# A change to a kernel

A Trainium2 kernel in Tile. Each change is traced through the code before it is run; then its result is given, and at the end why.

## The inputs

The reference program's inputs, by name, type and shape:

~~~text
L0_attn_x: float32 [2, 2048, 256]
L0_attn_Wq: float32 [256, 256]
L0_attn_bq: float32 [256]
L0_attn_Wk: float32 [256, 256]
L0_attn_bk: float32 [256]
L0_attn_Wv: float32 [256, 256]
L0_attn_bv: float32 [256]
L0_attn_Wo: float32 [256, 256]
L0_attn_bo: float32 [256]
L0_attn_rel_bias: float32 [32, 16]
L0_attn_W1: float32 [256, 256]
L0_attn_b1: float32 [256]
L0_attn_W2: float32 [256, 256]
L0_attn_b2: float32 [256]
L0_ffn_q_node_w: float32 [15, 256]
L0_ffn_q_node_b: float32 [15]
L0_ffn_q_w1: float32 [16, 256, 64]
L0_ffn_q_b1: float32 [16, 64]
L0_ffn_q_w2: float32 [16, 64, 256]
L0_ffn_q_b2: float32 [16, 256]
L0_ffn_k_node_w: float32 [15, 256]
L0_ffn_k_node_b: float32 [15]
L0_ffn_k_w1: float32 [16, 256, 64]
L0_ffn_k_b1: float32 [16, 64]
L0_ffn_k_w2: float32 [16, 64, 256]
L0_ffn_k_b2: float32 [16, 256]
L0_ffn_v_node_w: float32 [15, 256]
L0_ffn_v_node_b: float32 [15]
L0_ffn_v_w1: float32 [16, 256, 64]
L0_ffn_v_b1: float32 [16, 64]
L0_ffn_v_w2: float32 [16, 64, 256]
L0_ffn_v_b2: float32 [16, 256]
~~~

## The kernel

This version passes the check below. Parts that the changes do not touch are left out, as marked.

~~~python
from contextlib import ExitStack, nullcontext
import numpy as np
import concourse.bass as bass
from concourse import mybir
F32 = mybir.dt.float32
F32R = mybir.dt.float32r
BF = mybir.dt.bfloat16
U32 = mybir.dt.uint32
AF = mybir.ActivationFunctionType
ALU = mybir.AluOpType
AX = mybir.AxisListType
DRAM = bass.MemoryType.DRAM
PSUM = bass.MemoryType.PSUM
P = 128
S = 2048
D = 256
NB = 16
NF = 3
NL = 16
NN = 15
TS = 64
NT = 48
NOV = NT - NL
SL = NT * TS
NU = NT // 4
W1C = 132
WC = W1C + D
WB = 4
VA = 17
FK, FV, FQ = 0, 1, 2
LEAD = 3
NWARM = 16
VT = 14.3
SA = ((2.5, 5.5), (5.5, 9), (9, 13.5))
SC = ((6, 8.6), (8.6, 11.4), (11.4, 14.1))
ORDER = ((FK, FV, FQ), (FK, FQ, FV))
class Net:
    def __init__(self, tc, ctx, I, out):
        self.tc, self.nc, self.I, self.out = tc, tc.nc, I, out
        pool = lambda n, b, **k: ctx.enter_context(tc.tile_pool(name=n, bufs=b, **k))
        self.const = pool("const", 1)
        self.sb = pool("sb", 2)
        self.ps = pool("ps", 2, space=PSUM)
        self.dr = pool("dr", 1, space=DRAM)
        self.st = [dict() for _ in range(2)]
        self.gates, self.wdma = [], None
        dd = lambda n, s, dt=F32: self.dr.tile(s, dt, name=n)
# ... lines 48 to 54 left out
    def at(self, t):
        self.tc.cur_priority = int(t)
    def k4(self, name):
        return self.sb.tile([P, 1024], F32, name=name, tag="k4", bufs=22)
    def psT(self, name="psT", tag="A"):
        if tag == "M":
            return self.psM(name)[:, :512]
        return self.ps.tile([P, 512], F32, name=name, tag="A", bufs=4)
    def psM(self, name="psM"):
        return self.ps.tile([P, 1024], F32, name=name, tag="M", bufs=2)
    def prob(self):
        k = self.bign % 6 * 1024
        self.bign += 1
        return self.big[:, k : k + 1024]
    def row(self, name, shape=(P, D)):
        return self.sb.tile(list(shape), F32, name=name, tag="row", bufs=10)
    def setup(self):
        nc, I, c = self.nc, self.I, self.const
        def load(name, shape, src, eng=None):
            t = c.tile(shape, F32, name=name)
            (eng or nc.sync).dma_start(t, src)
            return t
        self.ident = load("ident", [P, P], I["ident"])
        self.nwT = load("nwT", [P, 2, NF * NN], I["node_wT"].rearrange("(c p) n -> p c n", p=P))
        nb = load("nb", [P, NF * NN], I["node_b"].broadcast_to((P, NF * NN)))
        self.nnb = c.tile([P, NF * NN], F32, name="nnb")
        nc.vector.tensor_scalar(self.nnb, nb, -1.0, None, ALU.mult)
        self.iot = load("iot", [P, 64], I["iot"])
        tri32 = load("tri32", [P, P], I["tri"])
        self.tri = c.tile([P, P], BF, name="trib")
        nc.vector.tensor_copy(self.tri, tri32)
        self.onesb = c.tile([P, P], BF, name="onesb")
        nc.vector.memset(self.onesb, 1.0)
        warm = self.row("warm").bitcast(BF)
        nc.vector.memset(warm, 0.0)
        ps = self.psT("warm")
        for k in range(NWARM):
            nc.tensor.matmul(ps, warm[:, :P], warm, start=True, stop=True)
        self.wbase = load("wbase", [P, NF * NOV], I["wbase"])
        self.ilts = load("ilts", [P, NF * NL], I["ilts"])
        self.mhalf = c.tile([P, 16], F32, name="mhalf")
        nc.vector.memset(self.mhalf, -0.5)
        self.hid = []
        for k in range(4):
            h = c.tile([P, P], F32, name=f"hid{k}")
            nc.vector.memset(h[64:P, :], 0.0)
            nc.vector.memset(h[64:65, :], 1.0)
            self.hid.append(h)
        self.hidn = 0
        self.wb = []
        for k in range(WB):
            w = c.tile([P, 2, WC], F32, name=f"wb{k}")
            nc.gpsimd.memset(w[64:P, :, W1C:], 0.0)
            self.wb.append(w)
        self.big = c.tile([P, NL * WC], F32, name="big")
        self.wr = self.big.rearrange("p (l d) -> p l d", l=NL)
        self.bign = 0
        for k in range(0, NL, 4):
            nc.gpsimd.memset(self.wr[64:P, k : k + 4, W1C:], 0.0)
        self.wn = 0
        self.XS = [self.dr.tile([SL, D], F32, name=f"xs{k}") for k in range(3)]
        self.YS = [[self.dr.tile([SL, D], F32, name=f"ys{b}{f}") for f in range(NF)] for b in range(2)]
        self.qka = [None] * 3
    def zero_slots(self, k):
        nc = self.nc
        if k == 0:
            self.zero = self.row("zero")
            nc.gpsimd.memset(self.zero, 0.0)
        x = self.XS[k].rearrange("(a p) d -> p a d", p=P)
        m = 8
        for a in range(0, SL // P, m):
            nc.sync.dma_start(x[:, a : a + m], self.zero[:, None, :].broadcast_to((P, m, D)))
    def late_setup(self):
        nc, I, c = self.nc, self.I, self.const
        def load(name, shape, src):
            t = c.tile(shape, F32, name=name)
            nc.sync.dma_start(t, src)
            return t
        ch = "(c p) n -> p c n"
        self.WqT = load("WqT", [P, 2, D], I["WqT"].rearrange(ch, p=P))
        self.WkT = load("WkT", [P, 2, D], I["WkT"].rearrange(ch, p=P))
        self.WvT = load("WvT", [P, 2, D], I["WvT"].rearrange(ch, p=P))
        self.WoT = load("WoT", [P, 2, D], I["WoT"].rearrange(ch, p=P))
        self.bqk = load("bqk", [P, 2, 2], I["bqk"].rearrange("w (c p) -> p w c", p=P))
        self.bv = load("bv", [P, D], I["bv"].broadcast_to((P, D)))
        self.bo = load("bo", [P, D], I["bo"].broadcast_to((P, D)))
        self.b12 = load("b2", [P, D], I["b2"].broadcast_to((P, D)))
        self.rb = load("rb", [P, 2, 16], I["rb2"].broadcast_to((P, 2, 16)))
        self.far = load("far", [P, 2, P], I["farm"])
        ones = c.tile([P, 16], F32, name="ones")
        nc.vector.memset(ones, 1.0)
        zeros = c.tile([P, 16], F32, name="zeros")
        nc.vector.memset(zeros, 0.0)
        self.zrow = self.dr.tile([1, S], F32, name="zrow")
        nc.sync.dma_start(self.zrow.rearrange("o (p a) -> (o p) a", p=P), zeros)
        self.one = self.dr.tile([1, S], F32, name="oned")
        nc.sync.dma_start(self.one.rearrange("o (p a) -> (o p) a", p=P), ones)
        self.w12 = self.sb.tile([P, 4, D], F32, name="w12", tag="h4", bufs=1)
        w1, w2 = self.w12[:, 0:2], self.w12[:, 2:4]
        self.b1 = b1 = self.sb.tile([P, 2], F32, name="b1", tag="b1", bufs=1)
# ... lines 155 to 158 left out
        self.W12 = c.tile([P, 2, D], F32, name="W12")
        for m in range(2):
            ps = self.psT("psw", "bg")
            for k in range(2):
                nc.tensor.matmul(ps[:, :D], w1[:, k, m * P : (m + 1) * P], w2[:, k, :], start=k == 0, stop=k == 1)
            nc.vector.tensor_copy(self.W12[:, m, :], ps[:, :D])
            yield
        ps = self.psT("psw", "bg")
        for k in range(2):
            nc.tensor.matmul(ps[:, :D], b1[:, k : k + 1].broadcast_to((P, P)), w2[:, k, :], start=k == 0, stop=k == 1)
        nc.vector.tensor_tensor(self.b12, ps[:, :D], self.b12, ALU.add)
        yield
    def behind(self):
        return self.tc.issue_after(self.wdma.ins) if self.wdma else nullcontext()
    def pool(self, m):
        if self.gates:
            self.gates[1] = m.ins
    def stats(self, x, mv):
        st = self.sb.tile([P, 6], F32, name="bnst", tag="bnst", bufs=3)
        self.nc.vector.bn_stats(st, x)
        self.nc.vector.bn_aggr(mv, st)
    def rstd(self, mv, n, eps):
        r = self.sb.tile([P, n], F32, name="rstd", tag=f"rstd{n}", bufs=5)
        v = self.sb.tile([P, n], F32, name="veps", tag=f"veps{n}", bufs=5)
        self.nc.vector.tensor_scalar(v, mv, eps, None, ALU.add)
        self.pool(self.nc.gpsimd.tensor_tensor(r, v, self.mhalf[:, :n], ALU.pow))
        return r
    def route_load(self, b, g, src):
        st = self.st[b]
        xt = self.k4("xn").rearrange("p (i d) -> p i d", i=4)
        st.setdefault("xn", [None] * 4)[g] = xt
        with self.behind():
            self.nc.sync.dma_start(xt, src[g * 512 : (g + 1) * 512].rearrange("(i p) d -> p i d", p=P))
    def layer_norm(self, x, mv, r, share):
        nc = self.nc
        for i in range(4):
            if i == 3 and share == "act":
                nm = self.sb.tile([P, 1], F32, name="nmean", tag="nmean", bufs=5)
                nc.vector.tensor_scalar(nm, mv[:, i, 0:1], -1.0, None, ALU.mult)
                nc.scalar.activation(x[:, i], x[:, i], AF.Identity, bias=nm)
                nc.scalar.activation(x[:, i], x[:, i], AF.Copy, scale=r[:, i : i + 1])
                continue
            (nc.gpsimd if i == 3 and share else nc.vector).tensor_scalar(
                x[:, i], x[:, i], mv[:, i, 0:1], r[:, i : i + 1], ALU.subtract, ALU.mult
            )
            if i < 2:
                yield
    def route_group(self, b, g, tag="bg", share=True):
        nc = self.nc
        st = self.st[b]
        if g == 0:
            st["bits"] = self.sb.tile([P, NB, NF * NN], BF, name="bits", tag="bits", bufs=1)
        xt = st["xn"][g]
        mv = self.sb.tile([P, 4, 2], F32, name="mv", tag="mv4", bufs=5)
# ... lines 213 to 217 left out
        yield
        yield from self.layer_norm(xt, mv, r, share)
        xT = self.k4("xT").rearrange("p (c t) -> p c t", c=2)
        for c in range(2):
            yield
            pt = self.psT("ptr", tag)
            for i in range(4):
                nc.tensor.transpose(pt[:, i * P : (i + 1) * P], xt[:, i, c * P : (c + 1) * P], self.ident)
            nc.scalar.copy(xT[:, c, :], pt)
        yield
        sc = self.psT("psc", "bg")
        for i in range(4):
            for c in range(2):
                nc.tensor.matmul(
                    sc[:, i * 64 : i * 64 + NF * NN], xT[:, c, i * P : (i + 1) * P], self.nwT[:, c, :],
                    start=c == 0, stop=c == 1,
                )
        nc.vector.tensor_tensor(
            st["bits"][:, 4 * g : 4 * g + 4, :],
            sc[:, :256].rearrange("p (i n) -> p i n", i=4)[:, :, : NF * NN],
            self.nnb[:, None, :].broadcast_to((P, 4, NF * NN)),
            ALU.is_ge,
        )
    def route_sort(self, b, f0=0, f1=NF):
        nc, v = self.nc, self.nc.vector
        st = self.st[b]
        n = f1 - f0
        G = NB * n
        bits = st["bits"].rearrange("p i (f n) -> p i f n", f=NF)[:, :, f0:f1]
        def shape(t, s):
            k = "abc"[: len(s) - 1]
            pat = "p (%s) -> p %s" % (" ".join(k), " ".join(k))
            return t[:, : int(np.prod(s[1:]))].rearrange(pat, **dict(zip(k, s[1:])))
        def T(name, s, dt=F32, bufs=1):
            m = int(np.prod(s[1:])) * NF // n
            return shape(self.sb.tile([P, m], dt, name=name, tag=name, bufs=bufs), s)
        def R(n, s):
            return shape(self.k4(n), s)
        cur = None
        for lev in range(4):
            w = 1 << lev
            nx = T(f"oh{lev}", [P, G, 2 * w], BF)
            n4 = nx.rearrange("p (i f) (w t) -> p i f w t", f=n, t=2)
            bl = bits[:, :, :, w - 1 : 2 * w - 1]
            if lev == 0:
                v.tensor_copy(n4[:, :, :, :, 1], bl)
                v.tensor_scalar(n4[:, :, :, :, 0], bl, -1.0, 1.0, ALU.mult, ALU.add)
            else:
                c4 = cur.rearrange("p (i f) w -> p i f w", f=n)
                v.tensor_tensor(n4[:, :, :, :, 1], c4, bl, ALU.mult)
                v.tensor_tensor(n4[:, :, :, :, 0], c4, n4[:, :, :, :, 1], ALU.subtract)
            cur = nx
            yield
        oh = cur.rearrange("p g l -> p (g l)")
        W = n * NL
        e01 = self.k4("ex").bitcast(BF)
        e01 = [e01[:, 1024 * k : 1024 * k + NB * W] for k in range(2)]
        ex = e01[0]
        v.memset(ex[:, :W], 0.0)
        v.tensor_copy(ex[:, W:], oh[:, : (NB - 1) * W])
        for k in range(4):
            s = W << k
            e2 = e01[(k + 1) % 2]
            v.tensor_copy(e2[:, :s], ex[:, :s])
            v.tensor_tensor(e2[:, s:], ex[:, s:], ex[:, : NB * W - s], ALU.add)
            ex = e2
            yield
        rk = R("rk", [P, NB, W])
        for lo in (0, NB * W // 2):
            ps = self.psT("psr", "bg")
            hi = lo + NB * W // 2
            nc.tensor.matmul(ps[:, : NB * W // 2], self.tri, oh[:, lo:hi], start=True, stop=False)
            nc.tensor.matmul(ps[:, : NB * W // 2], self.onesb, ex[:, lo:hi], start=False, stop=True)
            nc.scalar.copy(rk.rearrange("p i w -> p (i w)")[:, lo:hi], ps[:, : NB * W // 2])
            yield
        psn = self.psT("psn", "bg")
        nc.tensor.matmul(psn[:, :W], self.onesb, ex[:, (NB - 1) * W :], start=True, stop=False)
        nc.tensor.matmul(psn[:, :W], self.onesb, oh[:, (NB - 1) * W :], start=False, stop=True)
        yield
        cnt = T("cnt", [P, W])
        v.tensor_copy(cnt, psn[:, :W])
        yield
        il = self.iot[:, 16:32]
        v.tensor_scalar(cnt, cnt, -(TS + 1) / 2, 1 / TS, ALU.add, ALU.mult)
        v.tensor_scalar(cnt, cnt, 12582912.0, None, ALU.add)
        oc = T("oc", [P, n, NL])
        v.tensor_scalar(oc.rearrange("p f l -> p (f l)"), cnt, -12582912.0, 0.0, ALU.add, ALU.max)
        yield
        inc = T("inc0", [P, n, NL])
        v.tensor_copy(inc, oc)
        for k in range(4):
            s = 1 << k
            i2 = T(f"inc{(k + 1) % 2}", [P, n, NL])
            v.tensor_copy(i2[:, :, :s], inc[:, :, :s])
            v.tensor_tensor(i2[:, :, s:], inc[:, :, s:], inc[:, :, : NL - s], ALU.add)
            inc = i2
        yield
        gl = T("gl", [P, n, NL])
        v.tensor_tensor(gl, inc, oc, ALU.subtract)
        v.tensor_tensor(gl, gl, il[:, None, :].broadcast_to((P, n, NL)), ALU.subtract)
        v.tensor_scalar(gl, gl, NL - 1.0, float(TS), ALU.add, ALU.mult)
        glx = gl.rearrange("p f l -> p (f l)")[:, None, :].broadcast_to((P, NB, W))
        yield
        t1 = R("t1", [P, NB, W])
        v.scalar_tensor_tensor(t1, rk, float(TS), glx, ALU.is_ge, ALU.mult)
        yield
        v.tensor_tensor(rk, rk, self.ilts[:, None, :W].broadcast_to((P, NB, W)), ALU.add)
        yield
        v.tensor_tensor(t1, t1, rk, ALU.add)
        yield
        v.tensor_tensor(t1.rearrange("p i w -> p (i w)"), t1.rearrange("p i w -> p (i w)"), oh, ALU.mult)
        yield
        sl = T("sl", [P, G])
        v.tensor_reduce(sl, t1.rearrange("p i (f l) -> p (i f) l", f=n), AX.X, ALU.add)
        pos = T("pos", [P, NB, n], U32, 4)
        v.tensor_copy(pos.rearrange("p i f -> p (i f)"), sl)
        for f in range(f0, f1):
            st["pos", f] = pos[:, :, f - f0 : f - f0 + 1]
        for f in range(f0, f1):
            st["ph", f] = st.get(("ph", f), 0) + 1
        yield
        lf = T("lf", [P, n * NOV])
        for f in range(n):
            le = R("le", [P, NOV, NL])
            v.tensor_tensor(
                le, inc[:, f : f + 1, :].broadcast_to((P, NOV, NL)),
                self.iot[:, 16 : 16 + NOV].unsqueeze(2).broadcast_to((P, NOV, NL)), ALU.is_le,
            )
            yield
            v.tensor_reduce(lf[:, f * NOV : (f + 1) * NOV], le, AX.X, ALU.add)
            yield
        v.tensor_scalar(lf, lf, NL - 1.0, None, ALU.min)
        v.tensor_tensor(lf, lf, self.wbase[:, f0 * NOV : f1 * NOV], ALU.add)
        wix = T("wix", [P, n * NOV // 4], U32, 4)
        l4 = lf.rearrange("p (a e) -> p e a", e=4)
        l2 = T("lf2", [P, 2, n * NOV // 4])
        for e in range(2):
            v.scalar_tensor_tensor(l2[:, e], l4[:, 2 * e + 1], 64.0, l4[:, 2 * e], ALU.mult, ALU.add)
        v.scalar_tensor_tensor(wix, l2[:, 1], 4096.0, l2[:, 0], ALU.mult, ALU.add)
        for f in range(f0, f1):
            st["wix", f] = wix[:, (f - f0) * NOV // 4 : (f - f0 + 1) * NOV // 4]
    def xs(self, b, f):
        return self.XS[ORDER[b].index(f)]
    def scatter(self, b, f, i):
        tc, st = self.tc, self.st[b]
        ws = st.setdefault(("ws", f, st["ph", f]), [])
        with ExitStack() as after:
            for g in self.gates + [m.ins for m in ws[:1]]:
                after.enter_context(tc.issue_after(g))
            m = self.nc.gpsimd.indirect_dma_start(
                out=self.xs(b, f), out_offset=bass.IndirectOffsetOnAxis(ap=st["pos", f][:, i], axis=0),
                in_=st["xn"][i // 4][:, i % 4], in_offset=None,
            )
# ... lines 371 to 374 left out
    def leaves(self, f, k):
        wt, ls, l0 = self.I["wt"], slice(k, k + 4), f * NL + k
        self.nc.sync.dma_start(self.wr[:, ls, :W1C], wt[l0 : l0 + 4, :, :W1C].rearrange("t p d -> p t d"))
        self.wdma = self.nc.sync.dma_start(self.wr[0:65, ls, W1C:], wt[l0 : l0 + 4, :65, W1C:].rearrange("t p d -> p t d"))
    def mlp(self, b, f, u, tags=("bg", "bg", "bg"), here=False):
        nc, st = self.nc, self.st[b]
        rows = slice(4 * u * TS, 4 * (u + 1) * TS)
        xs = self.sb.tile([P, 2, D], F32, name="xs", tag="xs", bufs=3)
        ld = nc.sync.dma_start(xs, self.xs(b, f)[rows].rearrange("(j p) d -> p j d", p=P))
        for m in st["ws", f, st["ph", f]]:
            info = mybir.DependencyInfo(mybir.DependencyClass.Sync, mybir.DependencyReason.DATA)
            self.tc.add_manual_dep(ld.ins, m.ins.name, info, reason="rows of every scatter")
        wt, ws, wn = self.I["wt"], [], self.wn
        for j in range(2):
            t = 4 * u + 2 * j
            if here and t < NL:
                ws.append(self.wr[:, t : t + 2])
                continue
            w = self.wb[self.wn % WB]
            self.wn += 1
            ws.append(w)
            if t < NL:
                l0 = f * NL + t
                nc.sync.dma_start(w[:, :, :W1C], wt[l0 : l0 + 2, :, :W1C].rearrange("t p d -> p t d"))
                self.wdma = nc.sync.dma_start(w[0:65, :, W1C:], wt[l0 : l0 + 2, :65, W1C:].rearrange("t p d -> p t d"))
                continue
            if j == 0:
                c = u - NL // 4
            if here and j == 0:
                lw = nc.vector.value_load(st["wix", f][0:1, c : c + 1], min_val=0, max_val=64**4 - 1)
# ... lines 405 to 407 left out
            for k in range(2):
                e = 2 * j + k
                l = lw // 64**e if e else lw
                if here:
                    nc.vector.tensor_copy(w[:, k], self.big[:, bass.ds(l % NL * WC, WC)])
                    continue
                l = l % 64 if e < 3 else l
                self.wdma = nc.sync.dma_start(w[:, k], wt[bass.ds(l, 1)].rearrange("t p d -> p (t d)"))
        yield
        pt = self.psT("pxt", tags[0])
        for j in range(2):
            for c in range(2):
                m = 2 * j + c
                nc.tensor.transpose(pt[:, m * P : (m + 1) * P], xs[:, j, c * P : (c + 1) * P], self.ident)
        xT = self.sb.tile([P, 512], F32, name="mxT", tag="mxT", bufs=2)
        nc.scalar.copy(xT, pt)
        yield
        p1 = self.psT("p1", tags[1])
        for j in range(2):
            for c in range(2):
                for k in range(2):
                    m = (4 * j + 2 * c + k) * TS
                    nc.tensor.matmul(
                        p1[64 * k : 64 * k + 64, j * TS : (j + 1) * TS], ws[j][:, k, c * 64 : c * 64 + 64], xT[:, m : m + TS],
                        start=c == 0, stop=c == 1,
                    )
        hs = [self.hid[(self.hidn + k) % 4] for k in range(2)]
        self.hidn += 2
        for j in range(2):
            for k in range(2):
                q, js = slice(64 * k, 64 * k + 64), slice(j * TS, (j + 1) * TS)
                nc.scalar.activation(hs[k][0:64, js], p1[q, js], AF.Relu, bias=ws[j][q, k, P : P + 1])
        yield
        assert self.wn - wn <= WB, "weights overwritten before their use"
        p2 = self.psT("p2", tags[2])
        for j in range(2):
            for k in range(2):
                nc.tensor.matmul(
                    p2[64 * k : 64 * k + 64, j * D : (j + 1) * D], hs[k][:, j * TS : (j + 1) * TS], ws[j][:, k, W1C:],
                    start=True, stop=True,
                )
        y = self.sb.tile([P, 2, D], F32, name="y", tag="ys", bufs=2)
        nc.scalar.copy(y.rearrange("p j d -> p (j d)"), p2)
        nc.sync.dma_start(self.YS[b][f][rows].rearrange("(j p) d -> p j d", p=P), y)
    def ungather(self, b, f, i, t):
        with ExitStack() as after:
            for g in self.gates:
                after.enter_context(self.tc.issue_after(g))
            self.gathered = self.nc.gpsimd.indirect_dma_start(
                out=t, out_offset=None, in_=self.YS[b][f],
                in_offset=bass.IndirectOffsetOnAxis(ap=self.st[b]["pos", f][:, i], axis=0),
            )
    def ffn_kst(self, b, i):
        st = self.st[b]
        if i % 4 == 0:
            st["kst", i // 4] = self.k4("kst").rearrange("p (i d) -> p i d", i=4)
        self.ungather(b, FK, i, st["kst", i // 4][:, i % 4])
    def ffn_k(self, b, i0):
        nc, st = self.nc, self.st[b]
        j = i0 // 4
        if i0 % 4 == 0:
            for n in ("kh", "kl"):
                st[n, j] = self.k4(n).bitcast(F32R).rearrange("p (c k) -> p c k", c=2)
        pt = self.psT("pkt")
        p4 = pt.rearrange("p (c i t) -> p c i t", c=2, i=2)
        for k in range(2):
# ... lines 474 to 477 left out
        kh, kl = st["kh", j][:, :, ks], st["kl", j][:, :, ks]
        nc.scalar.copy(kh, p3)
        nc.vector.tensor_tensor(kl, p3, kh.bitcast(F32), ALU.subtract)
    def ffn_vst(self, b, i):
        st = self.st[b]
        if i % 4 == 0:
            st["vst", i // 4] = self.k4("vst").rearrange("p (i d) -> p i d", i=4)
        self.ungather(b, FV, i, st["vst", i // 4][:, i % 4])
    def ffn_v(self, b, i):
        nc, st = self.nc, self.st[b]
        j = i // 4
        if i % 4 == 0:
            for n in ("vh", "vl"):
                st[n, j] = self.k4(n).bitcast(F32R).rearrange("p (i d) -> p i d", i=4)
        if ("vst", j) in st:
            vr = st["vst", j][:, i % 4]
# ... lines 494 to 498 left out
        vh, vl = st["vh", j][:, i % 4], st["vl", j][:, i % 4]
        nc.scalar.copy(vh, vr)
        nc.vector.tensor_tensor(vl, vr, vh.bitcast(F32), ALU.subtract)
    def ffn_s(self, b, i):
        nc, st = self.nc, self.st[b]
        qr = self.row("qr")
        self.ungather(b, FQ, i, qr)
        yield
        pt = self.psT("pqt", "A")
        for c in range(2):
            nc.tensor.transpose(pt[:, c * P : (c + 1) * P], qr[:, c * P : (c + 1) * P], self.ident)
        qh = self.sb.tile([P, 2, P], F32R, name="qh", tag="qh", bufs=2)
        ql = self.sb.tile([P, 2, P], F32R, name="ql", tag="ql", bufs=2)
        p3 = pt[:, :256].rearrange("p (c k) -> p c k", c=2)
        nc.scalar.copy(qh, p3)
        nc.vector.tensor_tensor(ql, p3, qh.bitcast(F32), ALU.subtract)
        terms = [(qh, c, r) for c in range(2) for r in ("kh", "kl")] + [(ql, c, "kh") for c in range(2)]
        m2 = self.sb.tile([P, 2], F32, name="m2", tag="m2", bufs=2)
        sh = []
        for h in range(2):
            yield
            ps = self.psM("s")
            for n, (q, c, r) in enumerate(terms):
                if n == 3:
                    yield
                for k in range(2):
# ... lines 525 to 527 left out
                    )
            nc.vector.tensor_reduce(m2[:, h : h + 1], ps, AX.X, ALU.max)
            sh.append(ps)
        nm = self.sb.tile([P, 1], F32, name="nm", tag="nm", bufs=2)
        nc.vector.tensor_reduce(nm, m2, AX.X, ALU.max)
        nc.vector.tensor_scalar(nm, nm, -1.0 / 16, None, ALU.mult)
        yield
        z2 = self.sb.tile([P, 2], F32, name="z2", tag="z2", bufs=3)
# ... lines 536 to 542 left out
    def ffn_o(self, b, i, src, dst):
        nc, st = self.nc, self.st[b]
# ... lines 545 to 548 left out
        def tr(g):
            tp = self.psT("ppt", "A")
            for k in range(4):
                kb = 4 * g + k
                nc.tensor.transpose(tp[:, k * P : (k + 1) * P], pr[kb // 8][:, kb % 8 * P : (kb % 8 + 1) * P], self.ident)
            ph = self.sb.tile([P, 512], F32R, name="ph", tag="ph", bufs=3)
            pl = self.sb.tile([P, 512], F32R, name="pl", tag="pl", bufs=3)
            nc.scalar.copy(ph, tp)
            nc.vector.tensor_tensor(pl, tp, ph.bitcast(F32), ALU.subtract)
            return ph, pl
        def mm(g, ph, pl):
            for k in range(4):
                kb = 4 * g + k
                for n, (p, r) in enumerate(((ph, "vh"), (ph, "vl"), (pl, "vh"))):
                    nc.tensor.matmul(
                        acc[:, :D], p[:, k * P : (k + 1) * P], st[r, g][:, k, :],
                        start=kb == 0 and n == 0, stop=kb == 15 and n == 2,
                    )
# ... lines 567 to 569 left out
        yield
        acc = self.psT("oacc", "A")
        mm(0, *a[0])
        yield
# ... lines 574 to 580 left out
        z = self.sb.tile([P, 1], F32, name="z", tag="z", bufs=2)
        nc.vector.tensor_reduce(z, z2, AX.X, ALU.add)
        nc.vector.tensor_scalar(z, z, 2.0, None, ALU.mult)
        nc.vector.reciprocal(z, z)
        o = self.row("o")
        nc.vector.scalar_tensor_tensor(o, acc[:, :D], z, xr, ALU.mult, ALU.add)
        nc.sync.dma_start(dst[i * P : (i + 1) * P], o)
    def mid_prep(self, b, g):
        nc = self.nc
        h = self.sb.tile([P, 4, D], F32, name="h", tag="h4", bufs=1)
        nc.sync.dma_start(h, self.X1[b][g * 512 : (g + 1) * 512].rearrange("(i p) d -> p i d", p=P))
        yield
        mv = self.sb.tile([P, 4, 2], F32, name="mv", tag="mv4", bufs=5)
# ... lines 594 to 598 left out
        yield
        yield from self.layer_norm(h, mv, r, False)
        hT = self.k4("hT").rearrange("p (c t) -> p c t", c=2)
        for c in range(2):
            yield
            pt = self.psT("pht", "bg")
            for i in range(4):
                nc.tensor.transpose(pt[:, i * P : (i + 1) * P], h[:, i, c * P : (c + 1) * P], self.ident)
            nc.scalar.copy(hT[:, c, :], pt)
        yield
        for i in range(4):
            nc.gpsimd.tensor_tensor(h[:, i], h[:, i], self.bo, ALU.add)
        nc.sync.dma_start(self.H[b][g * 512 : (g + 1) * 512].rearrange("(i p) d -> p i d", p=P), h)
        for w, (wt, dst) in enumerate(((self.WqT, self.QD), (self.WkT, self.KD))):
            for m in range(2):
                ps = self.psT("pqk", "bg")
                for c in range(2):
                    nc.tensor.matmul(ps, wt[:, c, m * P : (m + 1) * P], hT[:, c, :], start=c == 0, stop=c == 1)
                hi = self.sb.tile([P, 512], F32R, name="qhi", tag="xs", bufs=3)
                lo = self.sb.tile([P, 512], F32R, name="qlo", tag="ys", bufs=2)
                bias = self.bqk[:, w, m : m + 1]
                nc.scalar.activation(hi, ps, AF.Identity, bias=bias)
                nc.vector.scalar_tensor_tensor(lo, ps, bias, hi.bitcast(F32), ALU.add, ALU.subtract)
                rows = slice(m * P, (m + 1) * P)
                nc.sync.dma_start(dst[b][0, rows, g * 512 : (g + 1) * 512], hi.bitcast(F32))
                nc.sync.dma_start(dst[b][1, rows, g * 512 : (g + 1) * 512], lo.bitcast(F32))
                yield
        for i in range(4):
            ps = self.psT("pv", "bg")
            for c in range(2):
                nc.tensor.matmul(ps[:, :D], hT[:, c, i * P : (i + 1) * P], self.WvT[:, c, :], start=c == 0, stop=c == 1)
            va = self.sb.tile([P, NB, VA], F32, name="va", tag="va", bufs=2)
# ... lines 631 to 638 left out
    def head_load(self, b, h, parts=2):
        nc, st = self.nc, self.st[b]
        v = self.sb.tile([P, NB * VA + 16], F32, name="vv", tag="vv", bufs=3)
# ... lines 642 to 644 left out
        sl = (b * NB + h) % 3
# ... lines 646 to 666 left out
        st["mx", h] = self.sb.tile([P, NB, 4], F32, name="mx", tag="mx", bufs=3)[:, :, :parts]
    def head_max(self, b, h, u):
        nc, st = self.nc, self.st[b]
# ... lines 670 to 673 left out
        ps = self.psM("pmx") if w == 2 else self.psT("pmx")
# ... lines 675 to 681 left out
    def head_shift(self, b, h):
        nc, st = self.nc, self.st[b]
        qka = st["q", h]
        m = self.sb.tile([P, NB], F32, name="m16", tag="m16", bufs=2)
# ... lines 686 to 689 left out
        mr = self.sb.tile([NB, P], F32R, name="mr", tag="mr", bufs=2)
        nc.scalar.activation(mr, pm[:NB, :P], AF.Copy, scale=-1.0)
        for e in range(2):
            nc.sync.dma_start(
                qka[e][48:49].bitcast(F32).rearrange("o (c t) -> o c t", c=8), mr[8 * e : 8 * e + 8].bitcast(F32)
            )
    def head_exp(self, b, h, kb, wide=False):
        nc, st = self.nc, self.st[b]
        qka = st["q", h]
# ... lines 699 to 714 left out
    def head_pv(self, b, h, kb):
        nc, st = self.nc, self.st[b]
        if kb == 0:
            st["pacc", h] = self.psT("pacc", "A")
        acc = st["pacc", h]
        pt = st.pop(("pt", h, kb))
        for j in range(4):
            nc.tensor.matmul(
                acc[32 * j : 32 * j + 32, :], st["vv", h][:, kb * VA : kb * VA + 32],
                pt[j // 2][:, j % 2 * 512 : j % 2 * 512 + 512],
                start=kb == 0, stop=kb == NB - 1, tile_position=(0, 32 * j),
            )
    def head_bias(self, b, h):
        nc, st = self.nc, self.st[b]
        tb = self.sb.tile([P, 3, P], F32, name="tb", tag="tb", bufs=2)
# ... lines 730 to 737 left out
        ps = self.psT("pnb", "bg")
# ... lines 739 to 747 left out
        sv = self.sb.tile([P, 2, 16], F32, name="sv", tag="sv", bufs=2)
# ... lines 749 to 756 left out
        fs = self.sb.tile([P, 16], F32, name="fs", tag="fs", bufs=2)
        nc.vector.tensor_copy(fs, pf[:, :16])
        st["fs", h] = fs
    def head_out(self, b, h):
        nc, st, v = self.nc, self.st[b], self.nc.vector
        row = self.row
        tok = slice(h * P, (h + 1) * P)
        ac = self.sb.tile([P, 512], F32, name="ac", tag="mxT", bufs=2)
# ... lines 765 to 780 left out
        rz = self.sb.tile([P, 4, 4, 1], F32, name="rz", tag="rz", bufs=2)
# ... lines 782 to 788 left out
        for x, y, wt, nm in ((a, hb, self.WoT, "pwo"), (hb, nb, self.W12, "pw12")):
# ... lines 790 to 802 left out
            mv = self.sb.tile([P, 2], F32, name="mv1", tag="mv1", bufs=2)
            self.stats(a, mv)
            r = self.sb.tile([P, 1], F32, name="r1", tag="r1", bufs=2)
# ... lines 806 to 810 left out
class Plan:
    def __init__(self):
        self.steps, self.n = [], 0
    def add(self, t, f):
        self.steps.append((t, len(self.steps), f))
        self.n = -1
    def spread(self, fs, t0, t1):
        for k, f in enumerate(fs):
            self.add(t0 + (t1 - t0) * k / len(fs), f)
    def gen(self, g, ts):
        for t in ts:
            self.add(t, lambda: next(g, None))
    def run(self, pos):
        if self.n < 0:
            self.steps.sort(key=lambda p: p[:2])
            self.n = 0
        while self.n < len(self.steps) and self.steps[self.n][0] <= pos:
            self.steps[self.n][2]()
            self.n += 1
    def flush(self):
        self.run(float("inf"))
def line(t0, t1, n):
    return [t0 + (t1 - t0) * k / n for k in range(n)]
def build(tc, I, out):
    with ExitStack() as ctx:
# ... lines 836 to 839 left out
        def scatters(b, f):
            return [lambda i=i: n.scatter(b, f, i) for i in range(NB)]
        def route(p, b, g, t, d=1):
            p.gen(n.route_group(b, g, share=p is not pc), [t + d * x for x in (0, 0.07, 0.14, 0.21, 0.4, 0.47, 0.54, 0.75, 0.82, 0.95)])
        def prep(p, b, g, t, d=1):
            ts = (0, 0.3, 0.36, 0.42, 0.48, 0.66, 0.73, 0.8, 1.08, 1.16, 1.25, 1.33, 1.41, 1.49, 1.56, 1.63, 1.7, 1.8)
            p.gen(n.mid_prep(b, g), [t + d * x for x in ts])
        def sort(p, b, t0, t1, f0=0, f1=NF):
            p.gen(n.route_sort(b, f0, f1), [t0 + (t1 - t0) * (k + 2 * (k > 7) + (k > 10)) / 27 for k in range(24 + 2 * (f1 - f0))])
        def mlps(p, b, spans):
            ends = []
            for f, (t0, t1) in zip(ORDER[b], spans):
                d = (t1 - t0) / NU
                for u in range(NU):
                    t = t0 + u * d
                    ld = max([t - 1.95 * d] + [e + 1e-4 for e in ends[-2:-1]])
                    p.gen(n.mlp(b, f, u), [ld, max(ld, t - 1.4 * d), max(ld, t - 0.7 * d), t])
                    ends.append(t)
        def stage(blocks, plan, hooks):
            N = len(blocks)
            o = [n.ffn_o(b, i, src, dst) for b, i, src, dst in blocks]
            s = [n.ffn_s(b, i) for b, i, _, _ in blocks]
            pos = [0.0]
            def go(k, part, g, cost):
                next(g, None)
                pos[0] += cost
                for f in hooks.get((k, part), ()):
                    f()
                plan.run(pos[0])
            none = iter(())
            S = lambda k: s[k] if k < N else none
# ... lines 871 to 884 left out
            def loop():
                for k in range(N):
                    pos[0] = float(k)
                    go(k, "S0a", S(k + 2), 0.105)
                    go(k, "tr1", o[k], 0.035)
# ... lines 890 to 905 left out
        def values(b, j):
            return [lambda i=i: n.ffn_v(b, i) for i in range(4 * j, 4 * j + 4)]
        def keys(b):
            return [lambda i=i: n.ffn_k(b, i) for i in range(0, NB, 2)]
        def change(p):
            k = keys(1)
            p.spread([lambda i=i: n.ffn_kst(1, i) for i in range(NB)], 9.5, 13)
            p.spread([lambda i=i: n.ffn_vst(1, i) for i in range(8)], VT, VT + 0.7)
            p.spread([lambda i=i: n.ffn_vst(1, i) for i in range(8, NB)], max(14.6, VT + 0.7), VT + 1.4)
            for j, t in enumerate((15.7, 15.85, 16.1, 16.3)):
                p.spread(values(1, j), t, t + 0.1)
            return {(13, "mm3"): k[0:4], (14, "S0a"): k[4:6], (14, "tr1"): k[6:8]}
        plan = Plan()
        put = plan.add
        def sroute(b, t0, t1, t2):
            for g in range(4):
                gg = n.route_group(b, g, "A", "act")
                put(t0 + (t1 - t0) * g / 4, lambda gg=gg: list(gg))
            if b:
                put(t2, lambda: list(n.route_sort(b)))
                return
            k, qv = n.route_sort(b, 0, 1), n.route_sort(b, 1, NF)
            for j, g in enumerate((k, qv)):
                put(t2 + j, lambda g=g: [next(g, None) for _ in range(23)])
                put(t2 + 2, lambda g=g: list(g))
        def xload(b, src, gs=range(4)):
            for g in gs:
                n.route_load(b, g, src)
# ... lines 934 to 943 left out
        for j, f in enumerate(ORDER[0]):
            plan.spread([lambda f=f, k=k: n.leaves(f, k) for k in range(0, NL, 4)], 52 + 45 * j if j else 5.5, 52 + 45 * j + 0.5 if j else 6)
            dt = 45 / NU
            for u in range(NU):
                g = n.mlp(0, f, u, ("M", "A", "A"), True)
                t = 52 + 45 * j + u * dt
                plan.gen(g, [max(52 + 45 * j, t - 0.9 * dt)] + [t + k * dt / 3 for k in range(3)])
        put(1.5, lambda: xload(1, xin[1]))
        sroute(1, 14, 20, 104)
# ... lines 953 to 959 left out
        with manual():
# ... lines 961 to 970 left out
            NH = len(seq)
# ... lines 972 to 1006 left out
                def do_max():
                    if s + 1 < NH:
                        f = next(maxs[s + 1], None) or (s + 2 < NH and next(maxs[s + 2], None))
                        if f:
                            f()
# ... lines 1012 to 1046 left out
            sort(pc, 1, 2.8, 4, 0, 1)
            sort(pc, 1, 4, 6, 1, NF)
            for f, t in zip(ORDER[1], (4, 6, 7.8)):
                pc.spread(scatters(1, f), t, t + 1.2)
# ... lines 1051 to 1053 left out
_BT = (8, 12, 16, 23, 32, 46, 64, 91)
def _bucket(n):
    m = abs(n)
    r = m if m < 8 else 7 + sum(m >= t for t in _BT)
    return min(r, 15) + (16 if n < 0 else 0)
def host(inputs):
    a = {k: np.ascontiguousarray(v) for k, v in inputs.items()}
    A = lambda n: a["L0_attn_" + n]
    Fn = lambda p, n: a[f"L0_ffn_{p}_{n}"]
    f32 = np.float32
    order = ("k", "v", "q")
    I = {}
    I["x"] = A("x").reshape(2 * S, D)
    I["node_wT"] = np.concatenate([Fn(p, "node_w") for p in order], 0).T
    I["node_b"] = np.concatenate([Fn(p, "node_b") for p in order], 0)[None]
    wt = np.zeros((64 // NL, NL, P, WC), f32)
    for f, p in enumerate(order):
        w1, b1, w2, b2 = (Fn(p, n) for n in ("w1", "b1", "w2", "b2"))
        wt[f, :, :, 0:64] = w1[:, :P]
        wt[f, :, :, 64:128] = w1[:, P:]
        wt[f, :, :64, 128] = b1
        wt[f, :, 64:, 128] = b1
        wt[f, :, :64, W1C:] = w2
        wt[f, :, 64, W1C:] = b2
    I["wt"] = wt.reshape(64, P, WC)
    for n in ("Wq", "Wk", "Wv", "Wo"):
        I[n + "T"] = A(n).T
    I["W1"] = A("W1")
    I["W2T"] = A("W2").T
    I["bqk"] = np.stack([A("bq"), A("bk")])
    for n in ("bv", "bo", "b1", "b2"):
        I[n] = A(n)[None]
    rb = A("rel_bias")
    I["rb2"] = np.stack([rb[31], rb[15]])[None]
    kp, dl, qp = np.meshgrid(np.arange(P), np.arange(-1, 2), np.arange(P), indexing="ij")
    bk = np.vectorize(_bucket)(kp + 128 * dl - qp)
    I["toep"] = np.moveaxis(rb[bk], -1, 0)
    tt = np.arange(P) // 8
    dt = tt[None, :] - tt[:, None]
    I["farm"] = np.stack([dt >= 2, dt <= -2], 1).astype(f32)
    I["ident"] = np.eye(P, dtype=f32)
    I["tri"] = np.triu(np.ones((P, P), f32), 1)
    io = np.zeros((P, 64), f32)
    io[:, 16 : 16 + NOV] = np.arange(NOV)
    I["iot"] = io
    I["wbase"] = np.tile(NL * np.repeat(np.arange(NF), NOV), (P, 1)).astype(f32)
    I["ilts"] = np.tile(float(TS) * np.arange(NL), (P, NF)).astype(f32)
    return {k: np.ascontiguousarray(v) for k, v in I.items()}
def kernel(**inputs):
    import concourse.bacc as _bacc
    import concourse.tile as _tile
    from concourse.bass_utils import run_bass_kernel_spmd as _run
    nc = _bacc.Bacc("TRN2", target_bir_lowering=False, num_devices=1)
    arrays = host(inputs)
    I = {n: nc.dram_tensor(n, v.shape, mybir.dt.from_np(v.dtype), kind="ExternalInput").ap() for n, v in arrays.items()}
    out = nc.dram_tensor("out", (2 * S, D), F32, kind="ExternalOutput").ap()
    with _tile.TileContext(nc, schedule_with_timeline_sim=True) as tc:
        build(tc, I, out)
    r = _run(nc, [arrays], core_ids=[0])
    return np.asarray(r.results[0]["out"]).reshape(2, S, D)
~~~

## The check

Each version is built for the chip and then run in the instruction-level simulator with its race detector on. The run must end, and the outputs must be finite and agree with the reference within bounds. A version can fail by a data race, a semaphore race, a deadlock, NaN or inf, wrong values, a read of memory that it has not written, or a refusal by the build. The simulator fills memory that was never written with NaN and refuses most reads of bytes that still belong to an earlier tile. Tile gives a tile its slot at its first write; tiles of one tag take their slots in the order in which the code first writes them, while other ready work may be reordered; a deadlock over slots is found when the kernel is built. The race detector takes semaphore waits and drains, with what follows from them, as order. Queue order serves between TensorE's matmuls and transposes, except in the row-tile case below; on another engine it does not order a compute instruction's write after an earlier compute instruction's read, whatever the distance. It also counts as data races, when nothing orders them, two engines on one PSUM bank and 32-partition quadrant, reads included; two matmuls from different row tiles of one tiling mode into one bank and quadrant; and two Pool instructions in which different Q7 cores both read or both write the same 16 partitions, the cores being counted from each operand's start partition. A wait on an engine's compute instruction covers its earlier compute instructions. Most reads of SBUF or PSUM bytes last written under another tensor's name are refused, padding included.

## Change 1, to the kernel above

~~~diff
--- before.py
+++ after.py
@@ -92,6 +92,11 @@
             nc.tensor.matmul(ps, warm[:, :P], warm, start=True, stop=True)
         self.wbase = load("wbase", [P, NF * NOV], I["wbase"])
         self.ilts = load("ilts", [P, NF * NL], I["ilts"])
+        self.ilg = load("ilg", [P, NL], I["ilg"])
+        self.lmask = load("lmask", [P, NF * (NL + 1)], I["lmask"])
+        self.smask = c.tile([P, NL * NB], BF, name="smask")
+        nc.gpsimd.memset(self.smask, 1.0)
+        nc.gpsimd.memset(self.smask.rearrange("p (w i) -> p w i", i=NB)[:, :, 0:1], 0.0)
         self.mhalf = c.tile([P, 16], F32, name="mhalf")
         nc.vector.memset(self.mhalf, -0.5)
         self.hid = []
@@ -242,7 +247,6 @@
         nc, v = self.nc, self.nc.vector
         st = self.st[b]
         n = f1 - f0
-        G = NB * n
         bits = st["bits"].rearrange("p i (f n) -> p i f n", f=NF)[:, :, f0:f1]
         def shape(t, s):
             k = "abc"[: len(s) - 1]
@@ -256,83 +260,76 @@
         cur = None
         for lev in range(4):
             w = 1 << lev
-            nx = T(f"oh{lev}", [P, G, 2 * w], BF)
-            n4 = nx.rearrange("p (i f) (w t) -> p i f w t", f=n, t=2)
-            bl = bits[:, :, :, w - 1 : 2 * w - 1]
+            nx = T(f"oh{lev}", [P, n, 2 * w * NB], BF)
+            n4 = nx.rearrange("p f (w t i) -> p f w t i", w=w, t=2)
+            bl = bits[:, :, :, w - 1 : 2 * w - 1].rearrange("p i f w -> p f w i")
             if lev == 0:
-                v.tensor_copy(n4[:, :, :, :, 1], bl)
-                v.tensor_scalar(n4[:, :, :, :, 0], bl, -1.0, 1.0, ALU.mult, ALU.add)
+                v.tensor_copy(n4[:, :, :, 1], bl)
+                v.tensor_scalar(n4[:, :, :, 0], bl, -1.0, 1.0, ALU.mult, ALU.add)
             else:
-                c4 = cur.rearrange("p (i f) w -> p i f w", f=n)
-                v.tensor_tensor(n4[:, :, :, :, 1], c4, bl, ALU.mult)
-                v.tensor_tensor(n4[:, :, :, :, 0], c4, n4[:, :, :, :, 1], ALU.subtract)
+                c4 = cur.rearrange("p f (w i) -> p f w i", w=w)
+                v.tensor_tensor(n4[:, :, :, 1], c4, bl, ALU.mult)
+                v.tensor_tensor(n4[:, :, :, 0], c4, n4[:, :, :, 1], ALU.subtract)
             cur = nx
             yield
-        oh = cur.rearrange("p g l -> p (g l)")
         W = n * NL
-        e01 = self.k4("ex").bitcast(BF)
-        e01 = [e01[:, 1024 * k : 1024 * k + NB * W] for k in range(2)]
-        ex = e01[0]
-        v.memset(ex[:, :W], 0.0)
-        v.tensor_copy(ex[:, W:], oh[:, : (NB - 1) * W])
-        for k in range(4):
-            s = W << k
-            e2 = e01[(k + 1) % 2]
-            v.tensor_copy(e2[:, :s], ex[:, :s])
-            v.tensor_tensor(e2[:, s:], ex[:, s:], ex[:, : NB * W - s], ALU.add)
-            ex = e2
-            yield
-        rk = R("rk", [P, NB, W])
-        for lo in (0, NB * W // 2):
+        N = W * NB
+        oh = cur.rearrange("p f l -> p (f l)")
+        k4 = self.k4("ex").bitcast(BF)
+        ex, m1 = k4[:, :N], k4[:, 1024 : 1024 + N]
+        M = NL * NB
+        v.memset(ex.rearrange("p (f m) -> p f m", f=n)[:, :, 0:1], 0.0)
+        for lo in range(0, N, M):
+            hi = lo + M - 1
+            v.tensor_tensor_scan(ex[:, lo + 1 : hi + 1], oh[:, lo:hi], self.smask[:, 1:], 0.0, ALU.add, ALU.mult)
+            yield
+        last = lambda t: t.rearrange("p (w i) -> p w i", i=NB)[:, :, NB - 1]
+        psn = self.psT("psn", "bg")
+        nc.tensor.matmul(psn[:, :W], self.onesb, last(ex), start=True, stop=False)
+        nc.tensor.matmul(psn[:, :W], self.onesb, last(oh), start=False, stop=True)
+        yield
+        rk = R("rk", [P, W, NB])
+        rkf = rk.rearrange("p w i -> p (w i)")
+        for lo in range(0, N, 512):
             ps = self.psT("psr", "bg")
-            hi = lo + NB * W // 2
-            nc.tensor.matmul(ps[:, : NB * W // 2], self.tri, oh[:, lo:hi], start=True, stop=False)
-            nc.tensor.matmul(ps[:, : NB * W // 2], self.onesb, ex[:, lo:hi], start=False, stop=True)
-            nc.scalar.copy(rk.rearrange("p i w -> p (i w)")[:, lo:hi], ps[:, : NB * W // 2])
-            yield
-        psn = self.psT("psn", "bg")
-        nc.tensor.matmul(psn[:, :W], self.onesb, ex[:, (NB - 1) * W :], start=True, stop=False)
-        nc.tensor.matmul(psn[:, :W], self.onesb, oh[:, (NB - 1) * W :], start=False, stop=True)
-        yield
+            m = min(512, N - lo)
+            nc.tensor.matmul(ps[:, :m], self.tri, oh[:, lo : lo + m], start=True, stop=False)
+            nc.tensor.matmul(ps[:, :m], self.onesb, ex[:, lo : lo + m], start=False, stop=True)
+            nc.scalar.copy(rkf[:, lo : lo + m], ps[:, :m])
+            yield
         cnt = T("cnt", [P, W])
-        v.tensor_copy(cnt, psn[:, :W])
-        yield
-        il = self.iot[:, 16:32]
-        v.tensor_scalar(cnt, cnt, -(TS + 1) / 2, 1 / TS, ALU.add, ALU.mult)
-        v.tensor_scalar(cnt, cnt, 12582912.0, None, ALU.add)
-        oc = T("oc", [P, n, NL])
-        v.tensor_scalar(oc.rearrange("p f l -> p (f l)"), cnt, -12582912.0, 0.0, ALU.add, ALU.max)
-        yield
-        inc = T("inc0", [P, n, NL])
-        v.tensor_copy(inc, oc)
-        for k in range(4):
-            s = 1 << k
-            i2 = T(f"inc{(k + 1) % 2}", [P, n, NL])
-            v.tensor_copy(i2[:, :, :s], inc[:, :, :s])
-            v.tensor_tensor(i2[:, :, s:], inc[:, :, s:], inc[:, :, : NL - s], ALU.add)
-            inc = i2
-        yield
+        v.tensor_scalar(cnt, psn[:, :W], 1.0, -(TS + 1) / 2, ALU.max, ALU.add)
+        v.tensor_scalar(cnt, cnt, 1 / TS, 12582912.0, ALU.mult, ALU.add)
+        oc = T("oc", [P, n, NL + 1])
+        v.memset(oc[:, :, 0:1], 0.0)
+        v.tensor_scalar(oc[:, :, 1:], cnt.rearrange("p (f l) -> p f l", f=n), -12582912.0, None, ALU.add)
+        yield
+        sm = T("sm", [P, n, NL + 1])
+        fl = lambda t: t.rearrange("p f l -> p (f l)")
+        v.tensor_tensor_scan(fl(sm), fl(oc), self.lmask[:, : n * (NL + 1)], 0.0, ALU.add, ALU.mult)
         gl = T("gl", [P, n, NL])
-        v.tensor_tensor(gl, inc, oc, ALU.subtract)
-        v.tensor_tensor(gl, gl, il[:, None, :].broadcast_to((P, n, NL)), ALU.subtract)
-        v.tensor_scalar(gl, gl, NL - 1.0, float(TS), ALU.add, ALU.mult)
-        glx = gl.rearrange("p f l -> p (f l)")[:, None, :].broadcast_to((P, NB, W))
-        yield
-        t1 = R("t1", [P, NB, W])
-        v.scalar_tensor_tensor(t1, rk, float(TS), glx, ALU.is_ge, ALU.mult)
-        yield
-        v.tensor_tensor(rk, rk, self.ilts[:, None, :W].broadcast_to((P, NB, W)), ALU.add)
-        yield
-        v.tensor_tensor(t1, t1, rk, ALU.add)
-        yield
-        v.tensor_tensor(t1.rearrange("p i w -> p (i w)"), t1.rearrange("p i w -> p (i w)"), oh, ALU.mult)
-        yield
-        sl = T("sl", [P, G])
-        v.tensor_reduce(sl, t1.rearrange("p i (f l) -> p (i f) l", f=n), AX.X, ALU.add)
-        pos = T("pos", [P, NB, n], U32, 4)
-        v.tensor_copy(pos.rearrange("p i f -> p (i f)"), sl)
+        ilg = self.ilg[:, None, :].broadcast_to((P, n, NL))
+        v.scalar_tensor_tensor(gl, sm[:, :, :NL], float(TS), ilg, ALU.mult, ALU.add)
+        yield
+        v.scalar_tensor_tensor(m1, rkf, float(TS), oh, ALU.is_ge, ALU.mult)
+        yield
+        rl = R("rl", [P, W, NB])
+        v.tensor_tensor(rl, rk, self.ilts[:, :W].unsqueeze(2).broadcast_to((P, W, NB)), ALU.add)
+        yield
+        v.tensor_tensor(rl.rearrange("p w i -> p (w i)"), rl.rearrange("p w i -> p (w i)"), oh, ALU.mult)
+        yield
+        v.tensor_tensor(
+            rk, m1.rearrange("p (w i) -> p w i", i=NB), fl(gl).unsqueeze(2).broadcast_to((P, W, NB)), ALU.mult
+        )
+        yield
+        v.tensor_tensor(rk, rk, rl, ALU.add)
+        yield
+        sl = T("sl", [P, n, NB])
+        v.tensor_reduce(sl, rk.rearrange("p (f l) i -> p f i l", f=n), AX.X, ALU.add)
+        pos = T("pos", [P, n, NB], U32, 4)
+        v.tensor_copy(fl(pos), fl(sl))
         for f in range(f0, f1):
-            st["pos", f] = pos[:, :, f - f0 : f - f0 + 1]
+            st["pos", f] = pos[:, f - f0].unsqueeze(2)
         for f in range(f0, f1):
             st["ph", f] = st.get(("ph", f), 0) + 1
         yield
@@ -340,7 +337,7 @@
         for f in range(n):
             le = R("le", [P, NOV, NL])
             v.tensor_tensor(
-                le, inc[:, f : f + 1, :].broadcast_to((P, NOV, NL)),
+                le, sm[:, f : f + 1, 1:].broadcast_to((P, NOV, NL)),
                 self.iot[:, 16 : 16 + NOV].unsqueeze(2).broadcast_to((P, NOV, NL)), ALU.is_le,
             )
             yield
@@ -1097,6 +1094,8 @@
     io[:, 16 : 16 + NOV] = np.arange(NOV)
     I["iot"] = io
     I["wbase"] = np.tile(NL * np.repeat(np.arange(NF), NOV), (P, 1)).astype(f32)
+    I["ilg"] = np.tile(float(TS) * (NL - 1 - np.arange(NL)), (P, 1)).astype(f32)
+    I["lmask"] = np.tile((np.arange(NF * (NL + 1)) % (NL + 1) > 0).astype(f32), (P, 1))
     I["ilts"] = np.tile(float(TS) * np.arange(NL), (P, NF)).astype(f32)
     return {k: np.ascontiguousarray(v) for k, v in I.items()}
 def kernel(**inputs):
~~~

### Trace

1. The hunks, in order.
- `setup`: new const tiles `ilg` [P,16], `lmask` [P,51], `smask` [P,256] bf16. The first two are loaded by DMA, the third is written by two Pool memsets.
- `route_sort` head: `G` is dropped.
- Levels: `oh0..oh3` change layout from (i f)(leaf) to f (leaf i). Tags and sizes stay.
- Prefix: the doubling loop becomes `tensor_tensor_scan` per f into `ex`. The second half of the same `k4` tile is named `m1`.
- `psn` moves ahead of the `psr` loop, which now runs in steps of 512.
- `cnt`/`oc`/`inc` become `cnt`, `oc` [P,n,17] and `sm` [P,n,17] by a scan; `gl` comes from `ilg`.
- `t1` goes; `m1` and `rl` (a `k4` tile) come; `rk` is rewritten. `sl` and `pos` become [P,n,NB].
- `le` reads `sm[...,1:]`. `host` adds `ilg` and `lmask`.

2. Constants: who writes them? `load("ilg", ...)` and `load("lmask", ...)` fill whole tiles from [128,16] and [128,51] host arrays: `NF * (NL + 1)` = 51. `smask` is memset to 1.0 whole, then column 0 of each 16 to 0.0. Both Pool memsets start at partition 0, so each Q7 core writes its own 16 partitions. Every byte is written under its own name before `route_sort`. Closed.

3. Levels. For lev 0, w=1, `nx` is [P,n,32] and `n4[:, :, :, 1]` is [P,n,1,16]; `bl` is [P,n,1,16] with strides 15, 1, 45. For lev 3, w=8, `nx` is [P,n,256]; `c4` of the previous [P,n,128] is [P,n,8,16]. Leaf 2w+t, then i, comes out as intended. Each operand has at most three free dimensions, and `bl` already needed three in the n=2 sort. `T` sizes: n·2w·16·3/n = 96w elements, as before. Closed.

4. Scan for `ex`. n=3: N=768, M=256, lo = 0, 256, 512. For lo=0, hi=255: `ex[:, 1:256]` from `oh[:, 0:255]` with `smask[:, 1:]`, 255 elements each. Read as (previous + oh)·mask, `ex[1]`=oh[0], and `ex[16]` is zeroed by smask[16]=0, so the prefix restarts per leaf. `ex[0]`, `ex[256]` and `ex[512]` come from the memset of `[:, :, 0:1]`. Counts are at most 15, exact in bf16. Whether the builder objects to a bf16 scan output is not shown; the old code also stored these sums as bf16 through adds. The operands are SBUF on VectorE. Nothing against it is found.

5. Matmuls. `last(ex)` is [P,W] with stride 16, offset 15; `last(oh)` likewise. Their sum over partitions gives all counts. `psr`: n=3 takes 512 then 256 columns, n=1 takes 256, each within one 2 KiB bank. Each group is closed before its copy. The Trainium skill's PSUM page lets the first matmul of a group clear the bits of its bank; `psn` and `psr` are separate tiles. Closed.

6. Numbers. `max 1.0, add -32.5`, then `/64 + 12582912`: count 0 gives -0.492, rounded to 0; count 64 gives 0.492, 0; count 65 gives 0.508, 1. This equals the old clamped result. `sm`: index 0 of each 17 is masked to 0, and `sm[1+l]` is the inclusive sum. `gl` = 64·exclusive + 64·(15−l), as `(inc − oc − il + 15)·64` was. `le` takes `1:`, the inclusive sums. For the n=2 sort, the first 34 columns of `lmask` repeat the same period. Position = `m1·gl + (rk+ilts)·oh`, the old value. `pos[:, f - f0].unsqueeze(2)` then `[:, i]` gives [P,1]. Values agree.

7. Step counts. New yields: 4+n+1+r+1+1+5+1+2n with r=2 for n=3, else 1. That gives 17, 20, 24 for n=1, 2, 3. `sort` issues `24 + 2n` nexts, 26 or more, so every generator ends. `pos` is set at next 15 for n=1 and 16 for n=2, formerly 20. No reader finds the key missing.

8. `k4` slots. The tag has `bufs=22`. Within one sort, which `k4` tiles are live together?
- Old: `ex` was last read by the `psn` matmuls. After that `rk` and `t1`: two. During `psr`, `ex` and `rk`: two. Then `le` once those are freed.
- New: `m1` lies in the `ex` tile and is read by `v.tensor_tensor(rk, m1..., ..., ALU.mult)`, which comes after `rl = R("rl", ...)` is written from `rk`. At the first write of `rl`, `ex` and `rk` are both held: three.
Can `ex` be released without `rl`? The last read of `m1` writes `rk`, and that must follow the `rl` add's read of `rk`. The answer is no.

9. Is there room for a third? The tight place is the `pc` plan: `sort(pc, 1, 2.8, 4, 0, 1)`, `sort(pc, 1, 4, 6, 1, NF)`, scatters from 4 on. This runs beside the `ffn_s`/`ffn_o` blocks. `change` puts `keys(1)` at `(13, "mm3")` of such a stage, so its first 16 blocks are batch 0. `stage` and the callers of `pc` are partly left out; this placement is read from `change`, `SC` and `ORDER[1]`.
Held by batch 0 at position 2.8: `kh`, `kl` for j=0..3, 8 tiles, read by every `ffn_s` (the last is `S(k + 2)` at k=13). `vh`, `vl`, 8 tiles, are read by every `ffn_o` in `mm(g, ...)`. That is 16.
Held by batch 1: `st["xn"]` 4 tiles, because `scatter` reads `st["xn"][i // 4][:, i % 4]` for all three f, and it needs `pos`. That is 20.
The sort gets 22−20 = 2. Old: 2, a fit. New: 3, so 23 tiles against 22 slots.

10. Could a slot still come free later, since other ready work may be reordered?
- `xn`: released after the scatters, which need `pos`, which needs `rl`.
- `ex`, `rk`: by step 8, need `rl`.
- `kh`/`kl`/`vh`/`vl` of batch 0: released after the blocks up to k=13 and 15. These write `psT` tiles of tag "A" (`pqt`, `ppt`, `oacc`). The batch-1 `mlp` calls in span `SC`, from 6 on, also write tag "A": `pt = self.psT("pxt", tags[0])` with "bg" falls to `tag="A"`. Tiles of one tag are first written in code order, so the "A" tiles of blocks after 6 wait for `pxt`. `pxt` waits for `xs`, whose load has a manual dependency on every scatter. The scatters wait for `pos`, and so for `rl`.
The ring closes: `rl` → a `k4` slot → the end of batch 0's blocks → `pxt` → scatters → `pos` → `rl`.

11. Other sorts. The first sort of batch 0 has 8 `xn` tiles and few others, so three fit. The batch-1 sort at 104 comes before batch 0's keys fill the tag; the exact count lies in left-out lines. `psn` is held over `psr`, but its reader `cnt` depends on `psn` alone and can be scheduled. No further fault there.

12. Weighing. Arithmetic, shapes, initialisation and step counts close. The one open fault is the third simultaneous `k4` tile: `m1` keeps `ex` alive past the first write of `rl`, where the printed lines leave two slots. It would show as a slot cycle found when the kernel is built. The unseen part is the exact hosting of `pc`, and a lesser doubt is a builder rule on bf16 scans. The forecast is a deadlock over slots.

Verdict before the run: it deadlocks (chance of passing: 24 in 100).

### Result

The version deadlocked.

~~~text
DeadlockException: Deadlock detected!
Tile rl_28076 (needed by I-28077, InstTensorTensor from kernel.py::317) is waiting for a slot of tag 'k4' of pool 'sb' (bufs=22); all of that tag's slots are held by ex_28018, kh_27006, kh_27056, kh_27101, kh_27151, kl_27007, kl_27057, kl_27102, kl_27152, rk_28031, vh_27401, vh_27425, vh_27452, vh_27465, vl_27402, vl_27426, vl_27453, vl_27466, xn_23734, xn_24777, xn_25972, xn_27724.
If the tiles on a line above must be live at the same time, raise bufs= for their tag or give some of them another tag.
  line 1109, in kernel: with _tile.TileContext(nc, schedule_with_timeline_sim=True) as tc:
~~~

## Trying a fix

Steps 8 to 10 found this: rl_28076 waits while ex_28018, rk_28031, sixteen kh, kl, vh and vl tiles and four xn tiles hold all 22 k4 slots. A repair must finish the sum inside ex and rk, so rl goes.

~~~diff
--- before.py
+++ after.py
@@ -314,14 +314,12 @@
         v.scalar_tensor_tensor(m1, rkf, float(TS), oh, ALU.is_ge, ALU.mult)
         yield
-        rl = R("rl", [P, W, NB])
-        v.tensor_tensor(rl, rk, self.ilts[:, :W].unsqueeze(2).broadcast_to((P, W, NB)), ALU.add)
-        yield
-        v.tensor_tensor(rl.rearrange("p w i -> p (w i)"), rl.rearrange("p w i -> p (w i)"), oh, ALU.mult)
-        yield
-        v.tensor_tensor(
-            rk, m1.rearrange("p (w i) -> p w i", i=NB), fl(gl).unsqueeze(2).broadcast_to((P, W, NB)), ALU.mult
-        )
-        yield
-        v.tensor_tensor(rk, rk, rl, ALU.add)
+        v.tensor_tensor(rk, rk, self.ilts[:, :W].unsqueeze(2).broadcast_to((P, W, NB)), ALU.add)
+        yield
+        v.tensor_tensor(rkf, rkf, oh, ALU.mult)
+        yield
+        m3 = m1.rearrange("p (w i) -> p w i", i=NB)
+        v.tensor_tensor(m3, m3, fl(gl).unsqueeze(2).broadcast_to((P, W, NB)), ALU.mult)
+        yield
+        v.tensor_tensor(rkf, rkf, m1, ALU.add)
         yield
         sl = T("sl", [P, n, NB])
~~~

The sort now holds only ex and rk, so 22 tiles meet 22 slots, and the yield count stays. The new risk is rounding: m1 keeps its product with gl in bf16, but gl is 64 times an integer well below 256, which bf16 holds exactly. Both in-place writes cover exactly the elements read. What the deadlock may have hidden, such as the scans' values or a slot cycle elsewhere, weighs more than the patch. Chance of passing: 84 in 100.

The patched version passed the check.

The pass bears out the cause and shows no second fault that the check can find; the patched version was not run on a chip. The patch cures the fault: it takes away the third tile and keeps the scans, the layout and `m1`. The `gl` product now goes into `m1` and no longer waits for a read of `rk`; in turn, the first in-place write to `rk` must follow the read of `rkf` that makes `m1`. "A repair must finish the sum inside ex and rk" is too strict: the message also names more `bufs` or another tag, which would serve if SBUF has the room. "Both in-place writes" is wrong: there are four, two to `rk` before `m3`, then `m3`, then `rkf`.

## Why change 1 failed

A tile keeps its slot until its last use is done, and a slice such as `m1` counts as its whole tile, here `ex`. When that last read must follow the first write of a later tile of the tag, the two can never share a slot. In the original kernel the last reads of `ex` were the `psn` matmuls, so its slot could pass to `t1`.

On a chip. The build stops while the instructions are being ordered, so no program exists and nothing reaches a chip.

The trace in hindsight. The forecast was right. Steps 8 and 9 decided it.

Step 9's hosting of `pc` rested on left-out lines. Step 10's ring through `pxt` and tag "A" is likely; the message names only 'k4'. Step 11's count for other sorts was a guess. The pass of the patched version settles step 4's doubt: the builder and simulator accept the bf16 scan, which that version keeps.

To carry over. When a change makes the last read of a pooled tile later, for instance by putting a new temporary into its spare half, find that tile's new last read and whether it must follow the first write of a later tile of the same tag. Then count the tag's live tiles at that write against `bufs`, including long-lived ones of other stages.
